# A change to a kernel

A Trainium2 kernel in raw Bass. Each change is traced through the code before it is run; then its result is given, and at the end why.

## The inputs

From the reference program:

~~~python
kernel_name = 'mk_early_fusion_d1_tok_img768_r4_2cabc1'
~~~

The reference program's inputs, by name, type and shape:

~~~text
x: float32 [8, 3, 96, 96]
txt: float32 [8, 512, 192]
L0_tok_W: float32 [192, 768]
L0_tok_b: float32 [192]
L0_attn_Wq: float32 [192, 192]
L0_attn_Wk: float32 [192, 192]
L0_attn_Wv: float32 [192, 192]
L0_attn_Wo: float32 [192, 192]
L0_attn_gammas: float32 [3]
L0_attn_gn_weight: float32 [192]
L0_attn_gn_bias: float32 [192]
L0_ffn_router_w: float32 [16, 192]
L0_ffn_w1: float32 [192, 3072]
L0_ffn_w2: float32 [3072, 192]
~~~

## The kernel

This version passes the check below. Parts that the changes do not touch are left out, as marked.

~~~python
from contextlib import ExitStack
import concourse.bass as bass
from concourse import mybir
F32 = mybir.dt.float32
F32R = mybir.dt.float32r
ALU = mybir.AluOpType
ACT = mybir.ActivationFunctionType
AX = mybir.AxisListType
P = 128
B = 8
D = 192
IMG = 36
TXT = 512
L = IMG + TXT
NT = -(-L // P)
LAST = L - (NT - 1) * P
HALF = L // 2
H = 3
HD = D // H
# ... lines 20 to 25 left out
WIDTH = [LX - I * P for I in range(NT)]
OFF = [sum(WIDTH[:I]) for I in range(NT)]
PW = sum(WIDTH)
E = 16
EW = [128] * 8 + [256] * 8
TILE_E = [e for e in range(E) for _ in range(EW[e] // P)]
NW = len(TILE_E)
# ... lines 33 to 35 left out
W2_PART = NW // 4
CREDIT = 1
QK_W, V_W, O_W, R_W = 512, 256, D, E
AW = QK_W + V_W + O_W + R_W
DECAY_L = 127 + L + 1
def rows(I):
    return P if I < NT - 1 else LAST
def nth(b, per, k):
    return b * per + k
def early_fusion(nc, patches, txt, tok_w, tok_b, gammas, gn_w, gn_b, attn_w, w1, w2, out):
    ctx = ExitStack()
    phase_a, staging = ExitStack(), ExitStack()
    def sb(name, shape, dt=F32, scope=ctx):
        return scope.enter_context(nc.sbuf_tensor(name, shape, dt))
    def sem(name):
        return ctx.enter_context(nc.semaphore(name))
# ... lines 52 to 57 stand in the diff
            return sb(name, shape, dt, staging)
        aw_raw = sg("aw_raw", [P, 2, AW])
        pat, tokw = sg("pat", [P, KT, B * IMG]), sg("tokw", [P, KT, D])
# ... lines 61 to 65 left out
        w1_hi, w1_lo = sb("w1_hi", [P, 2, NW * P], F32R), sb("w1_lo", [P, 2, NW * P], F32R)
        w_raw = sb("w_raw", [P, W2_PART * 256])
        w1_raw = w_raw[:, 0:2 * W1_SHARE].rearrange("p (c n) -> p c n", c=2)
        w2_first = w_raw[:, :].rearrange("p (k n) -> p k n", k=W2_PART)
        def sa(name, shape, dt=F32):
            return sb(name, shape, dt, phase_a)
# ... lines 72 to 86 left out
        lower_count = sa("lower_count", [P, NT])
        xn2 = sa("xn2", [P, NT, 256])
        ot = sa("ot", [P, 2, L])
# ... lines 90 to 96 stand in the diff
        nmr, nmrb = sa("nmr", [P, NT]), sa("nmrb", [P, NT])
        neg_half, zeros = sa("neg_half", [P, NT]), sa("zeros", [P, NT])
        mx = [sa(f"mx{i}", [P, NT]) for i in range(2)]
# ... lines 100 to 110 left out
        chosen, tsum, tinv, comb = sa("chosen", [P, NT, E]), sa("tsum", [P, NT]), sa("tinv", [P, NT]), sa("comb", [P, NT, E])
# ... lines 112 to 121 left out
        w2_hi, w2_lo = sb("w2_hi", [P, NW, P], F32R), sb("w2_lo", [P, NW, P], F32R)
        w2_r = sb("w2_r", [P, NW, P], F32R)
# ... lines 124 to 127 left out
        ld_aw, ld_pat, ld_gam, ld_gn = sem("ld_aw"), [sem("ld_pat0"), sem("ld_pat1")], sem("ld_gam"), sem("ld_gn")
        ld_h0, ld_h = sem("ld_h0"), sem("ld_h")
        consts = sem("consts")
        decay_built, decay_stored, ld_decay = sem("decay_built"), sem("decay_stored"), sem("ld_decay")
        aw_hi_ready, aw_lo_ready = sem("aw_hi_ready"), sem("aw_lo_ready")
        emb_done, emb_copied, embt_done, embt_copied = sem("emb_done"), sem("emb_copied"), sem("embt_done"), sem("embt_copied")
        ln1_var, ln1_rstd, ln1_normed, xn_ready = sem("ln1_var"), sem("ln1_rstd"), sem("ln1_normed"), sem("xn_ready")
        ln2_rstd, ln2_normed = sem("ln2_rstd"), sem("ln2_normed")
        xt_done, xt_ext, xt_hi, xt_lo = sem("xt_done"), sem("xt_ext"), sem("xt_hi"), sem("xt_lo")
        qk_done, qk_hi, qk_lo = sem("qk_done"), sem("qk_hi"), sem("qk_lo")
        v_done, v_copied = sem("v_done"), sem("v_copied")
        s_done, decayed, nm_ready = sem("s_done"), sem("decayed"), sem("nm_ready")
        exp_done, den_ready, probs_ready = sem("exp_done"), sem("den_ready"), sem("probs_ready")
# ... lines 141 to 149 stand in the diff
        phase = sem("phase")
        tick = {n: sem(f"tick_{n}") for n in ("dve", "pool", "pe")}
        ld_w1, ld_w2, w1_split = sem("ld_w1"), sem("ld_w2"), sem("w1_split")
        w2_hi_ready, w2_lo_ready, w2_split = sem("w2_hi_ready"), sem("w2_lo_ready"), sem("w2_split")
        ld_x2, ld_gate = sem("ld_x2"), [sem(f"ld_gate{i}") for i in range(4)]
        up_done, gelu_done, gated, act_hi_ready, act_lo_ready = sem("up_done"), sem("gelu_done"), sem("gated"), sem("act_hi_ready"), sem("act_lo_ready")
        down_done, acc_a_copied, acc_r_copied = sem("down_done"), sem("acc_a_copied"), sem("acc_r_copied")
        outt_done, out_ready, out_stored = sem("outt_done"), sem("out_ready"), sem("out_stored")
# ... lines 158 to 160 left out
        def iterations(eng, body):
            body(0, tail=False, router=False, more=True)
            body(1, tail=True, router=False, more=True)
            with eng.Fori(2, B - 1) as b:
                body(b, tail=True, router=True, more=True)
            body(B - 1, tail=True, router=True, more=False)
        def end_of_phase_a(eng):
            eng.drain().then_inc(phase, 1)
            eng.wait_ge(phase, 5)
        def tokens(ap, b, I):
            return ap[:rows(I), bass.ds(b, 1), I, :].rearrange("p a d -> p (a d)")
        @block.sync
        def _(sp):
            def load_h(b0, b1, s):
# ... lines 175 to 179 left out
                sp.dma_start(h[0:LAST, b0:b1, NT - 1, :], src[:, TXT - LAST:TXT, :].rearrange("b p d -> p b d")).then_inc(s, 16)
# ... lines 181 to 196 left out
            sp.dma_start(decay[:, :, :], shifted[:, :, 0:L]).then_inc(ld_decay, 16)
            def store_x2(u):
                sp.wait_ge(x2_lo, nth(u, 3, 3))
                sp.dma_start(x2_dram[bass.ds(u, 1), :, :].rearrange("a p n -> p (a n)"),
                             x2[:, :, :].rearrange("p c n -> p (c n)").bitcast(F32)).then_inc(x2_stored, 16)
# ... lines 202 to 208 stand in the diff
                sp.dma_start(x2_all[:, b, :, :].bitcast(F32), x2_dram[b].rearrange("p (c n) -> p c n", c=3)).then_inc(ld_x2, 16)
            def body(b, tail, router, more):
                sp.wait_ge(w1_split, nth(b, 1, 1))
                if more:
                    sp.dma_start(w1_raw, w1[:, :, bass.ds((b + 1) * W1_SHARE, W1_SHARE)]).then_inc(ld_w1, 16)
                else:
                    sp.dma_start(w2_first, w2[:, 0:W2_PART, :]).then_inc(ld_w2, 16)
                if router:
                    store_x2(b - 2)
                    store_ct(b - 2)
# ... lines 219 to 221 left out
            sp.wait_ge(x2_stored, CREDIT + 16 * (B - 2))
            load_x2(0)
            sp.wait_ge(ld_w2, 16)
            sp.dma_start(w2_others[:, :, :], w2[:, W2_PART:NW, :]).then_inc(ld_w2, 16)
            load_x2(1)
            sp.wait_ge(o_done, nth(B - 1, 2, 2))
            sp.wait_ge(ct_stored, CREDIT + 16 * (B - 2))
# ... lines 229 to 231 left out
            for b in range(2, B - 3):
                load_x2(b)
# ... lines 234 to 242 stand in the diff
                    last = LAST_OF[(e - 4) % E] + 1
                    sp.wait_ge(gated, nth(b, NW, last) if e >= 4 else nth(b - 1, NW, last))
                    src = comb_dram[bass.ds(b, 1), e, :].rearrange("a n -> (a n)").partition_broadcast(P)
                    sp.dma_start(gate[e % 4][:, :, :].rearrange("p a n -> p (a n)"), src).then_inc(ld_gate[e % 4], 16)
            def store_out(b):
                sp.wait_ge(out_ready, nth(b, 2, 2))
                dst = out[bass.ds(b, 1), :, :].rearrange("a n d -> (a n) d")
# ... lines 250 to 256 stand in the diff
            with sp.Fori(1, B) as b:
                gates(b, 0)
# ... lines 259 to 262 left out
        def _(pool):
            pool.memset(ident[:, :], 0.0)
            pool.drain()
# ... lines 266 to 273 left out
            pool.drain()
            pool.memset(head_mean[0:HD, 0:HD], 1.0 / HD)
            pool.memset(head_mean[HD:P, HD:P], 1.0 / HD)
            pool.drain()
            def rstd_of(b, var_sem, rs, m2, ve, nmean, ready):
                pool.wait_ge(var_sem, nth(b, 1, 1))
                pool.tensor_tensor(rs[:, :], ve[:, :], neg_half[:, :], ALU.pow)
                pool.tensor_tensor(nmean[:, :], zeros[:, :], m2[:, :, 0], ALU.subtract)
                pool.drain()
                pool.tensor_tensor(nmean[:, :], nmean[:, :], rs[:, :], ALU.mult).then_inc(ready, 1)
            def twice(b, normed, dst, ready):
                pool.wait_ge(normed, nth(b, 1, 1))
                apart(pool, "pool")
                pool.tensor_copy(dst[:, :, D:256], dst[:, :, P:D]).then_inc(ready, 1)
            def halve_w1(b):
# ... lines 289 to 297 left out
                pool.drain()
                for c in range(2):
                    last = pool.tensor_tensor(w1_lo[:, c, cols], w1_raw[:, c, :], w1_hi[:, c, cols], ALU.subtract)
                last.then_inc(w1_split, 1)
# ... lines 302 to 304 left out
            def gn_coefficients(t):
                pool.wait_ge(gn_var, nth(t, 1, 1))
                pool.tensor_tensor(grstd[:, :], gvar[:, :], neg_half[:, 0:2], ALU.pow)
                pool.drain()
                pool.tensor_tensor(gscale[:, :], grstd[:, :], gnw[:, :], ALU.mult)
                pool.drain()
                pool.tensor_tensor(gsub[:, :], gtot[:, :, 0], gscale[:, :], ALU.mult)
                pool.drain()
                pool.tensor_tensor(gshift[:, :], gnb[:, :], gsub[:, :], ALU.subtract).then_inc(y_coeff, 1)
            def second_norm(u):
                rstd_of(u, ln2_var, rstdb, mvb, vepsb, nmrb, ln2_rstd)
                twice(u, ln2_normed, xn2, xn2_ready)
            def body(b, tail, router, more):
                if router:
                    second_norm(b - 2)
                if more:
                    rstd_of(b + 1, ln1_var, rstd, mv, veps, nmr, ln1_rstd)
# ... lines 322 to 324 left out
                if more:
                    twice(b + 1, ln1_normed, xn, xn_ready)
# ... lines 327 to 333 stand in the diff
                part = slice(q * W2_PART, (q + 1) * W2_PART)
                src = w2_others[:, (q - 1) * W2_PART:q * W2_PART, :]
                pool.tensor_copy(w2_hi[:, part, :], src[:, :, 0:P])
                pool.tensor_copy(w2_r[:, part, :], src[:, :, P:256])
                pool.drain()
                pool.tensor_tensor(w2_lo[:, part, :], src[:, :, 0:P], w2_hi[:, part, :], ALU.subtract)
                pool.tensor_tensor(w2_r[:, part, HD:P], src[:, :, P + HD:256], w2_r[:, part, HD:P],
                                   ALU.subtract).then_inc(w2_split, 1)
        @block.scalar
        def _(sc_eng):
            a = sc_eng
            def copy(dst, src):
                return a.activation(dst, src, ACT.Copy)
            a.wait_ge(ld_aw, 16)
            copy(aw_hi[:, :, :], aw_raw[:, :, :]).then_inc(aw_hi_ready, 1)
# ... lines 349 to 357 stand in the diff
                last.then_inc(normed, 1)
            def x_hi(b):
                a.wait_ge(xt_ext, nth(b, 2, 1))
                copy(xa_hi[:, :], psf[:, 0:LX]).then_inc(xt_hi, 1)
                a.wait_ge(xt_ext, nth(b, 2, 2))
                copy(xb[:, :], psf[:, 1024:1024 + LX]).then_inc(xt_hi, 1)
# ... lines 364 to 373 left out
            def qk_round(b, tiles):
                for i, (dst, bank) in enumerate(((q01_hi, 6), (k01_hi, 4), (q2, 0), (k2_hi, 2))):
# ... lines 376 to 378 left out
                    copy(two(dst[:, :]), halves(bank)).then_inc(qk_hi, 1)
            def v_copy(b, parts):
                for i, (bank, t0, n) in enumerate(((5, 0, 2), (4, 2, 2), (3, 4, 1))):
# ... lines 382 to 387 left out
                    copy(v[:r, t0:t0 + n, P + HD:3 * P], src[:, :, HD:256]).then_inc(v_copied, 1)
# ... lines 389 to 417 left out
            def o_copy(b, i):
                a.wait_ge(o_done, nth(b, 2, i + 1))
                if i == 0 and not (isinstance(b, int) and b == 0):
                    a.wait_ge(y_lo, nth(b - 1, 2, 1))
                tail = 64 * i
                copy(ot[:, i, 0:512], ps[:, 6, :])
                copy(ot[:, i, 512:L], ps[:, 7, tail:tail + LAST]).then_inc(o_copied, 1)
# ... lines 425 to 432 left out
            def x2_round(t, bank):
                a.wait_ge(x2t_done, nth(t, 3, 1))
                a.wait_ge(x2_stored, CREDIT + 16 * t)
                copy(x2[:, 0, 512:L], ps[:, bank, X2_AT:X2_AT + LAST])
                copy(x2[:, 2, 512:L], ps[:, bank, X2_AT + 64:X2_AT + 64 + LAST]).then_inc(x2_hi, 1)
                a.wait_ge(x2t_done, nth(t, 3, 2))
                copy(x2[:, 0, 0:512], ps[:, 6, :]).then_inc(x2_hi, 1)
                a.wait_ge(x2t_done, nth(t, 3, 3))
                copy(x2[:, 2, 0:512], ps[:, 7, :]).then_inc(x2_hi, 1)
            def logits_copy(t):
                a.wait_ge(lg_done, nth(t, 1, 1))
                copy(lt[:, 0:L].rearrange("p (a n) -> p a n", a=2), ps[0:E, 6:8, 0:HALF]).then_inc(lt_copied, 1)
            def logits_exp(t):
                a.wait_ge(l_sub, nth(t, 1, 1))
                a.activation(lexp[:, :, :], lsub[:, :, :], ACT.Exp).then_inc(l_exp, 1)
            def comb_copy(t, bank):
# ... lines 449 to 455 stand in the diff
                if tail:
                    scale_probs(t)
# ... lines 458 to 460 left out
                if router:
                    norm_apply(u, rstdb, nmrb, ln2_rstd, xn2, ln2_normed)
# ... lines 463 to 502 left out
            def drain(t, u):
                scale_probs(t)
                pt_copy(t, 2)
                o_copy(t, 1)
                for i in range(2):
                    y_round(t, i)
# ... lines 509 to 522 stand in the diff
            x_hi(0)
# ... lines 524 to 531 stand in the diff
                    a.wait_ge(act_lo_ready, nth(b, NW, k - 2))
                a.activation(act[k % 3][:, :, :], ps[:, 2 * (k % 2):2 * (k % 2) + 2, 0:HALF],
                             ACT.Gelu_apprx_tanh).then_inc(gelu_done, 1)
            def act_round(b, k):
# ... lines 536 to 538 left out
                copy(act_hi[k % 3][:, :, :], act[k % 3][:, :, :]).then_inc(act_hi_ready, 1)
            def ffn(b, more):
# ... lines 541 to 544 left out
                if more:
                    gelu(b + 1, 0)
                act_round(b, NW - 1)
                if more:
                    act_round(b + 1, 0)
                    gelu(b + 1, 1)
                a.wait_ge(down_done, nth(b, NW, NW))
                copy(out_a[:, :].rearrange("p (a n) -> p a n", a=2), ps[:, 4:6, 0:HALF]).then_inc(acc_a_copied, 1)
# ... lines 553 to 560 stand in the diff
                ffn(b, True)
            ffn(B - 1, False)
        @block.vector
        def _(dve):
            dve.memset(drow[:, :, :], 0.0)
            dve.drain()
# ... lines 567 to 571 left out
            while n < L - 1:
                m = min(n, L - 1 - n)
                dve.drain()
# ... lines 575 to 583 left out
            def norm_stats(b, s6, m2, ve, signal):
                norm_parts(b, s6)
                dve.drain()
                norm_join(s6, m2, ve, signal)
            def norm_parts(b, s6, tiles=range(NT)):
                for I in tiles:
                    dve.bn_stats(s6[:rows(I), I, :], tokens(h, b, I))
            def norm_join(s6, m2, ve, signal):
                for I in range(NT):
                    dve.bn_aggr(m2[:rows(I), I, :], s6[:rows(I), I, :])
                dve.drain()
                dve.tensor_scalar(ve[:, :], m2[:, :, 1], EPS, None, ALU.add).then_inc(signal, 1)
# ... lines 596 to 602 left out
            dve.drain()
# ... lines 604 to 612 left out
            def score_padding():
                for t in (0, 1):
                    dve.memset(sc[t][:, :], NEG)
                dve.drain()
                for t in (0, 1):
                    for I in range(1, NT):
                        at = OFF[I] + WIDTH[I] - (NT - 1)
                        dve.memset(sc[t][:, at:at + I], 0.0)
            def sub(dst, src, hi):
                return dve.tensor_tensor(dst, src, hi, ALU.subtract)
# ... lines 623 to 626 left out
            def x_ext(b):
                for i, bank in enumerate((0, 2)):
                    dve.wait_ge(xt_done, nth(b, 2, i + 1))
                    dve.memset(ps[:, bank + 1, LAST:SUMS], 0.0)
                    dve.tensor_reduce(ps[:, bank + 1, SUMS:KEY_LAST],
                                      ps[:, bank, :].rearrange("p (t n) -> p t n", n=P), AX.X, ALU.add).then_inc(xt_ext, 1)
            def x_lo(b, chunks=(0, 1)):
                for c in chunks:
                    dve.wait_ge(xt_hi, nth(b, 2, c + 1))
                    if c == 0:
                        sub(xa_lo[:, :], psf[:, 0:LX], xa_hi[:, :]).then_inc(xt_lo, 1)
                    else:
                        sub(xb[HD:P, :], psf[HD:P, 1024:1024 + LX], xb[HD:P, :]).then_inc(xt_lo, 1)
            def qk_rest(b, tiles):
                for i, (dst, hi, bank) in enumerate(((q01_lo, q01_hi, 6), (k01_lo, k01_hi, 4), (q2, q2, 0), (k2_lo, k2_hi, 2))):
# ... lines 642 to 645 left out
                    sub(two(dst[p0:P, :]), halves(bank, p0), two(hi[p0:P, :])).then_inc(qk_lo, 1)
            def apply_decay(b, hh):
                s = hh % 2
                for I in range(NT):
# ... lines 650 to 653 left out
                    dst, tab = sc[s][:r, OFF[I]:OFF[I] + n], decay[:r, hh, 0:n]
                    if I == 0:
                        dst, tab, src = two(dst), two(tab), ps[:, 0:2, 0:HALF]
# ... lines 657 to 663 left out
                    if I in (0, NT - 1):
                        dve.drain()
                        cols = slice(0, 1) if I == 0 else slice(1, NT)
                        dve.tensor_scalar(nm[s][:, cols], mx[s][:, cols], -1.0, None, ALU.mult).then_inc(nm_ready, 1)
            def normalise(b, hh):
# ... lines 669 to 671 left out
                dve.drain()
                dve.tensor_tensor(den[s][:, :], den[s][:, :], row_sum[s][:, :], ALU.add)
                dve.drain()
# ... lines 675 to 677 left out
                dve.drain()
                for I in range(2 if hh == 2 else 0, NT):
                    t = pr[s][:rows(I), OFF[I]:OFF[I] + WIDTH[I]]
# ... lines 681 to 688 stand in the diff
                for i in range(2):
                    dve.bn_aggr(gmv[:, i, :], gst[:, i, :])
                dve.drain()
                dve.tensor_tensor(gtmp[:, :], gmv[:, :, 0], gmv[:, :, 0], ALU.mult)
                dve.drain()
                dve.tensor_tensor(gmv[:, :, 1], gmv[:, :, 1], gtmp[:, :], ALU.add).then_inc(gn_part, 1)
            def gn_variance(t):
                dve.wait_ge(gn_sum, nth(t, 1, 1))
                dve.tensor_copy(gtot[:, :, :], ps[:, 2, GN_AT:GN_AT + 4].rearrange("p (i k) -> p i k", i=2))
                dve.drain()
                dve.tensor_tensor(gtmp[:, :], gtot[:, :, 0], gtot[:, :, 0], ALU.mult)
                dve.drain()
                dve.tensor_tensor(gvar[:, :], gtot[:, :, 1], gtmp[:, :], ALU.subtract)
                dve.drain()
                dve.tensor_scalar(gvar[:, :], gvar[:, :], 0.0, EPS, ALU.max, ALU.add).then_inc(gn_var, 1)
            def y_rest(t):
                for i, (p0, lo, hi) in enumerate(((0, y01_lo, y01_hi), (HD, y2, y2))):
                    dve.wait_ge(y_hi, nth(t, 2, i + 1))
                    sub(lo[p0:P, :], ot[p0:P, i, :], hi[p0:P, :]).then_inc(y_lo, 1)
            def add_attention(t, banks, parts=(0, 1, 2)):
                for i in parts:
                    bank, t0, n = banks[i], 2 * i, (2, 2, 1)[i]
                    r = P if n == 2 else LAST
                    dve.wait_ge(wo_done, nth(t, 3, i + 1))
                    dst = h[:r, bass.ds(t, 1), t0:t0 + n, :].rearrange("p a t d -> p (a t) d")
                    src = ps[:r, bank, 0:256 * n].rearrange("p (t d) -> p t d", t=n)[:, :, 0:D]
                    dve.tensor_tensor(dst, src, dst, ALU.add).then_inc(wo_added, 1)
                dve.drain()
# ... lines 717 to 729 left out
            def router_shift(t):
                dve.wait_ge(lgn_done, nth(t, 1, 1))
                logits = ps[:, 2, LG_AT:LG_AT + NT * E].rearrange("p (t e) -> p t e", t=NT)
                dve.tensor_reduce(lmax[:, :], logits, AX.X, ALU.max)
                dve.drain()
                dve.tensor_tensor(lsub[:, :, :], logits, wide(lmax[:, :], E), ALU.subtract).then_inc(l_sub, 1)
            def router_choose(t):
# ... lines 737 to 740 left out
                dve.drain()
# ... lines 742 to 744 left out
                dve.drain()
                dve.reciprocal(tinv[:, :], tsum[:, :])
                dve.tensor_scalar(left[:, :, :], left[:, :, :], 0.0, None, ALU.is_lt)
                dve.drain()
                dve.tensor_tensor(chosen[:, :, :], left[:, :, :], lexp[:, :, :], ALU.mult)
                dve.drain()
                dve.tensor_tensor(comb[:, :, :], chosen[:, :, :], wide(tinv[:, :], E), ALU.mult).then_inc(comb_ready, 1)
            def body(b, tail, router, more):
# ... lines 753 to 762 left out
                if router:
                    dve.drain()
# ... lines 765 to 785 left out
                if more:
                    x_ext(b + 1)
                    if tail:
                        add_attention(t, (6, 7, 4), (0,))
                    x_lo(b + 1, (0,))
                    if tail:
                        add_attention(t, (6, 7, 4), (1,))
                    x_lo(b + 1, (1,))
                    if tail:
                        add_attention(t, (6, 7, 4), (2,))
# ... lines 796 to 810 stand in the diff
                router_shift(t)
                router_choose(t)
            score_padding()
            x_ext(0)
            x_lo(0)
# ... lines 816 to 824 stand in the diff
                dve.wait_ge(ld_gate[e % 4], 16 * (b * (E // 4) + e // 4 + 1))
                dve.tensor_tensor(act[k % 3][:, :, :], act[k % 3][:, :, :], gate[e % 4][:, :, :],
                                  ALU.mult).then_inc(gated, 1)
            def act_rest(b, k):
                dve.wait_ge(act_hi_ready, nth(b, NW, k + 1))
                sub(act_lo[k % 3][:, :, :], act[k % 3][:, :, :], act_hi[k % 3][:, :, :]).then_inc(act_lo_ready, 1)
            def ffn(b, more):
                weigh(b, 2)
# ... lines 833 to 846 left out
                for r, t0, n, bank in ((P, 0, NT - 1, 4), (LAST, NT - 1, 1, 5)):
# ... lines 848 to 851 left out
                    last = dve.tensor_tensor(hb[:, :, 0:P], main, hb[:, :, 0:P], ALU.add)
                last.then_inc(out_ready, 1)
                for hb, rest, part in groups:
                    dve.tensor_tensor(part, rest[:, :, HD:P], hb[:, :, P:D], ALU.add)
                dve.drain()
                for hb, rest, part in groups:
                    last = dve.tensor_tensor(hb[:, :, P:D], rest[:, :, 0:HD], part, ALU.add)
                last.then_inc(out_ready, 1)
# ... lines 860 to 867 stand in the diff
                ffn(b, True)
            ffn(B - 1, False)
        @block.tensor
        def _(pe):
            def mm(dst, w, x, start, stop):
                return pe.matmul(dst, w, x, start=start, stop=stop)
            def series(dst, pairs):
                for i, (w, x) in enumerate(pairs):
                    last = mm(dst, w, x, i == 0, i == len(pairs) - 1)
                return last
# ... lines 878 to 887 left out
            for b in range(B):
                at = (b % 2) * D
# ... lines 890 to 895 left out
            def x_transpose(b):
                pe.wait_ge(xn_ready, nth(b, 1, 1))
                if not isinstance(b, int) or b:
                    pe.wait_ge(decayed, nth(b - 1, NT * H, NT * H))
                for c in range(2):
                    for I in range(NT):
                        r = rows(I)
                        bank, at = (2 * c, I * P) if I < NT - 1 else (2 * c + 1, 0)
                        last = pe.transpose(ps[:, bank, at:at + r], xn[:r, I, c * P:(c + 1) * P], ident[:r, :r])
                    last.then_inc(xt_done, 1)
            def qk(b, tail, router):
                for tile, bank in ((0, 6), (1, 4), (2, 0), (3, 2)):
                    if tile == 0 and tail:
                        pe.wait_ge(o_copied, nth(b - 1, 2, 1))
                        if router:
                            pe.wait_ge(wo_added, nth(b - 2, 3, 2))
                    if tile == 1 and router:
                        pe.wait_ge(wo_added, nth(b - 2, 3, 3))
                    ah, al, bh, bl = weights(tile * P, (tile + 1) * P)
                    passes = ((ah, xa_hi, xt_hi, 1), (al, xa_hi, None, 0), (ah, xa_lo, xt_lo, 1), (bh, xb, xt_lo, 2), (bl, xb, None, 0))
# ... lines 916 to 921 left out
            def values(b, tail):
                ah, al, bh, bl = weights(QK_W, QK_W + V_W)
                for I in range(NT):
# ... lines 925 to 933 left out
                    bank, at = (5 - I // 2, (I % 2) * 256) if I < NT - 1 else (3, 0)
# ... lines 935 to 938 left out
            def scores(b, hh, tail, router):
# ... lines 940 to 945 left out
                for I in range(NT):
                    if hh == 0 and I < 2:
                        pe.wait_ge(qk_lo, nth(b, 4, 3 + I))
                    elif hh and I in (0, 1, 2):
                        k = (hh - 1) * NT + (1, 2, NT)[I]
                        pe.wait_ge(decayed, nth(b, NT * H, k))
                        if hh == 2 and I == 1 and router:
                            pe.wait_ge(l_sub, nth(b - 2, 1, 1))
                        if hh == 2 and I == 1 and tail:
                            pe.wait_ge(gn_var, nth(b - 1, 1, 1))
# ... lines 956 to 963 left out
                    else:
                        parts = [(ps[:r, 3, S_AT[I]:S_AT[I] + n], I * P, L)]
                    for dst, m0, m1 in parts:
                        last = series(dst, [(a_[g, q], b_[g, m0:m1]) for a_, b_ in pairs])
                    if I in (0, 1, 4):
                        last.then_inc(s_done, 1)
            def gn_sums(t, head):
                if head:
                    pe.wait_ge(decayed, nth(t + 1, NT * H, NT + 2))
                pe.wait_ge(gn_part, nth(t, 1, 1))
# ... lines 974 to 988 stand in the diff
                s = hh % 2
                def tile(dst, I, J):
                    n = P if J < NT - 1 else KEY_LAST
                    r, at = rows(I), OFF[I] + (J - I) * P
                    return pe.transpose(dst, pr[s][:r, at:at + n], ident[:r, :r])
                for g in groups:
                    if g == 0:
                        pe.wait_ge(probs_ready, nth(b, H, hh + 1))
                        if hh == 2:
                            pe.wait_ge(probs_scaled, nth(b, 1, 1))
                        for I in range(NT - 1):
                            last = tile(ps[:KEY_LAST, 5, I * P:(I + 1) * P], I, NT - 1)
                    elif g == 1:
                        tile(ps[:KEY_LAST, 4, 0:LAST], NT - 1, NT - 1)
                        for I in range(3):
                            last = tile(ps[:, 4, 64 + I * P:64 + (I + 1) * P], I, 2)
                    elif g == 2:
                        pe.wait_ge(pt_copied, nth(b, 4 * H, 4 * hh + 1))
                        for I in range(4):
                            last = tile(ps[:, 5, I * P:(I + 1) * P], I, 3)
                    else:
                        pe.wait_ge(pt_copied, nth(b, 4 * H, 4 * hh + 2))
                        for I in range(2):
                            tile(ps[:, 4, I * P:(I + 1) * P], I, 1)
                        last = tile(ps[:, 4, 2 * P:3 * P], 0, 0)
                    last.then_inc(pt_done, 1)
            def attend(b, hh):
                first, last_head = hh != 1, hh != 0
                tail = 64 if hh == 2 else 0
                cols = slice(hh * P, (hh + 1) * P)
                pe.wait_ge(pt_copied, nth(b, 4 * H, 4 * hh + 2))
                mm(ps[:, 6, :], v[:KEY_LAST, 4, cols], pt[:KEY_LAST, 0, :], first, False)
                mm(ps[:, 7, tail:tail + LAST], v[:KEY_LAST, 4, cols], pt[:KEY_LAST, 1, 0:LAST], first, last_head)
                mm(ps[:, 6, 0:3 * P], v[:, 2, cols], pt[:, 1, 64:64 + 3 * P], False, False)
                pe.wait_ge(pt_copied, nth(b, 4 * H, 4 * hh + 3))
                mm(ps[:, 6, :], v[:, 3, cols], pt[:, 2, :], False, False)
                pe.wait_ge(pt_copied, nth(b, 4 * H, 4 * hh + 4))
                mm(ps[:, 6, 0:2 * P], v[:, 1, cols], pt[:, 3, 0:2 * P], False, False)
# ... lines 1027 to 1034 stand in the diff
                last.then_inc(x2t_done, 1)
                for c, bank in ((0, 6), (1, 7)):
                    for I in range(NT - 1):
                        last = pe.transpose(ps[:, bank, I * P:(I + 1) * P], xn2[:, I, c * P:(c + 1) * P], ident[:, :])
                    last.then_inc(x2t_done, 1)
            def logits(u):
                ah, al, bh, bl = weights(QK_W + V_W + O_W, AW)
                pe.wait_ge(x2_lo, nth(u, 3, 3))
                for n, bank in ((0, 6), (1, 7)):
                    c = slice(n * HALF, (n + 1) * HALF)
                    last = series(ps[0:E, bank, 0:HALF],
                                  [(ah, x2[:, 0, c]), (al, x2[:, 0, c]), (ah, x2[:, 1, c]), (bh, x2[:, 2, c]), (bl, x2[:, 2, c])])
                last.then_inc(lg_done, 1)
            def logits_transpose(u, head):
                pe.wait_ge(lt_copied, nth(u, 1, 1))
                if head:
                    pe.wait_ge(decayed, nth(u + 2, NT * H, NT + 2))
                apart(pe, "pe")
                for I in range(NT):
                    at = LG_AT + I * E
                    last = pe.transpose(ps[:, 2, at:at + E], lt[:, I * P:(I + 1) * P], ident[0:E, 0:E])
                last.then_inc(lgn_done, 1)
            def comb_transpose(u, first):
                pe.wait_ge(comb_ready, nth(u, 1, 1))
                for I in range(NT):
                    bank, at = (first, I * P) if I < NT - 1 else (first + 1, 0)
                    last = pe.transpose(ps[0:E, bank, at:at + P], comb[:, I, :], ident[:, :])
                last.then_inc(ct_done, 1)
            def body(b, tail, router, more):
                t, u = b - 1, b - 2
                qk(b, tail, router)
                if tail:
                    pe.wait_ge(qk_lo, nth(b, 4, 2))
                    probs_transpose(t, 2, (0, 1))
                scores(b, 0, tail, router)
                if tail:
                    probs_transpose(t, 2, (2, 3))
                    pe.wait_ge(qk_lo, nth(b, 4, 1))
                    attend(t, 2)
                scores(b, 1, tail, router)
# ... lines 1075 to 1081 stand in the diff
                if router:
                    logits(u)
                probs_transpose(b, 0, (2, 3))
                if router:
                    logits_transpose(u, True)
                if tail:
                    gn_sums(t, True)
                pe.wait_ge(v_copied, nth(b, 3, 3))
                if tail and not router:
                    pe.wait_ge(o_copied, nth(t, 2, 2))
# ... lines 1092 to 1095 left out
                probs_transpose(b, 1, (2, 3))
                attend(b, 1)
                if more:
                    x_transpose(b + 1)
                if not more:
                    pe.wait_ge(decayed, nth(b, NT * H, NT * H))
                if router:
                    comb_transpose(u, 4 if more else 0)
# ... lines 1104 to 1135 stand in the diff
                if k >= 2 or not isinstance(b, int) or b:
                    pe.wait_ge(gelu_done, nth(b, NW, k - 1))
                w = slice(k * P, (k + 1) * P)
                for n in parts:
                    def x(c):
                        return x2_all[:, bass.ds(b, 1), c, n * HALF:(n + 1) * HALF].rearrange("p a n -> p (a n)")
                    last = series(ps[:, 2 * (k % 2) + n, 0:HALF],
                                  [(w1_hi[:, 0, w], x(0)), (w1_lo[:, 0, w], x(0)), (w1_hi[:, 0, w], x(1)),
# ... lines 1144 to 1149 stand in the diff
                    pe.wait_ge(w2_lo_ready, 1)
                elif isinstance(b, int) and b == 0 and k % W2_PART == 0:
                    pe.wait_ge(w2_split, k // W2_PART)
# ... lines 1153 to 1156 left out
                for n in range(2):
                    mm(ps[:, 4 + n, 0:HALF], w2_hi[:, k, :], hi[:, n, :], first, False)
# ... lines 1159 to 1166 left out
            def ffn(b, more):
# ... lines 1168 to 1173 left out
                if more:
                    up(b + 1, 2, (0,))
                pe.wait_ge(acc_a_copied, nth(b, 1, 1))
                pe.wait_ge(acc_r_copied, nth(b, 1, 1))
                for I in range(NT):
                    r = rows(I)
                    bank, at = (4, I * P) if I < NT - 1 else (5, 0)
                    pe.transpose(ps[:r, bank, at:at + P], out_a[:, I * P:I * P + r], ident[:, :])
                    last = pe.transpose(ps[:r, bank + 2, at:at + P], out_r[:, I * P:I * P + r], ident[:, :])
                last.then_inc(outt_done, 1)
# ... lines 1184 to 1195 stand in the diff
S_AT = {2: 0, 3: L - 2 * P, 4: (L - 2 * P) + (L - 3 * P)}
def _stack(np, wt):
# ... lines 1198 to 1230 left out
~~~

## The check

Each version is built for the chip and then run in the instruction-level simulator with its race detector on. The run must end, and the outputs must be finite and agree with the reference within bounds. A version can fail by a data race, a semaphore race, a deadlock, NaN or inf, wrong values, a read of memory that it has not written, or a refusal by the build. The simulator fills memory that was never written with NaN and refuses most reads of bytes that still belong to an earlier tile. The race detector takes semaphore waits and drains, with what follows from them, as order. Queue order serves between TensorE's matmuls and transposes, except in the row-tile case below; on another engine it does not order a compute instruction's write after an earlier compute instruction's read, whatever the distance. It also counts as data races, when nothing orders them, two engines on one PSUM bank and 32-partition quadrant, reads included; two matmuls from different row tiles of one tiling mode into one bank and quadrant; and two Pool instructions in which different Q7 cores both read or both write the same 16 partitions, the cores being counted from each operand's start partition. A wait on an engine's compute instruction covers its earlier compute instructions. Most reads of SBUF or PSUM bytes last written under another tensor's name are refused, padding included.

## Change 1, to the kernel above

~~~diff
--- before.py
+++ after.py
@@ -52,6 +52,7 @@
     with ctx:
         h = sb("h", [P, B, NT, D])
         ident = sb("ident", [P, P])
+        ct = sb("ct", [E, L])
         ps = ctx.enter_context(nc.psum_tensor("ps", [P, 8, 512], F32))
         psf = ps[:, :, :].rearrange("p b n -> p (b n)")
         def sg(name, shape, dt=F32):
@@ -90,7 +91,6 @@
         y01_hi, y01_lo, y2 = sa("y01_hi", [P, L], F32R), sa("y01_lo", [P, L], F32R), sa("y2", [P, L], F32R)
         x2 = sa("x2", [P, 3, L], F32R)
         lt = sa("lt", [E, NT * P])
-        ct = sa("ct", [E, NT * P])
         st6, mv, veps = sa("st6", [P, NT, 6]), sa("mv", [P, NT, 2]), sa("veps", [P, NT])
         rstd = sa("rstd", [P, NT])
         st6b, mvb, vepsb, rstdb = sa("st6b", [P, NT, 6]), sa("mvb", [P, NT, 2]), sa("vepsb", [P, NT]), sa("rstdb", [P, NT])
@@ -141,9 +141,10 @@
         probs_scaled = sem("probs_scaled")
         pt_done, pt_copied = sem("pt_done"), sem("pt_copied")
         o_done, o_copied = sem("o_done"), sem("o_copied")
-        gn_part, gn_sum, gn_var, gn_rstd = sem("gn_part"), sem("gn_sum"), sem("gn_var"), sem("gn_rstd")
+        gn_part, gn_sum, gn_var = sem("gn_part"), sem("gn_sum"), sem("gn_var")
         y_coeff, y_hi, y_lo = sem("y_coeff"), sem("y_hi"), sem("y_lo")
         wo_done, wo_added, ln2_var, xn2_ready = sem("wo_done"), sem("wo_added"), sem("ln2_var"), sem("xn2_ready")
+        last_normed = sem("last_normed")
         x2t_done, x2_hi, x2_lo, x2_stored = sem("x2t_done"), sem("x2_hi"), sem("x2_lo"), sem("x2_stored")
         lg_done, lt_copied, lgn_done, l_sub, l_exp = sem("lg_done"), sem("lt_copied"), sem("lgn_done"), sem("l_sub"), sem("l_exp")
         comb_ready, ct_done, ct_copied, ct_stored = sem("comb_ready"), sem("ct_done"), sem("ct_copied"), sem("ct_stored")
@@ -202,7 +203,7 @@
             def store_ct(u):
                 sp.wait_ge(ct_copied, CREDIT + nth(u, 1, 1))
                 sp.dma_start(comb_dram[bass.ds(u, 1), :, :].rearrange("a e n -> e (a n)"),
-                             ct[:, 0:L]).then_inc(ct_stored, 16)
+                             ct[:, :]).then_inc(ct_stored, 16)
             def load_x2(b):
                 if b:
                     sp.wait_ge(ld_x2, 16 * b)
@@ -234,9 +235,7 @@
             store_x2(B - 2)
             store_ct(B - 2)
             store_x2(B - 1)
-            store_ct(B - 1)
             sp.wait_ge(x2_stored, CREDIT + 16 * B)
-            sp.wait_ge(ct_stored, CREDIT + 16 * B)
             end_of_phase_a(sp)
             def gates(b, first, end=E):
                 for e in range(first, end):
@@ -250,7 +249,9 @@
                 src = h[:, bass.ds(b, 1), :, :].rearrange("p a t d -> p (a t) d")
                 sp.dma_start(dst[0:(NT - 1) * P, :].rearrange("(t p) d -> p t d", p=P), src[:, 0:NT - 1, :]).then_inc(out_stored, 16)
                 sp.dma_start(dst[(NT - 1) * P:L, :], src[0:LAST, NT - 1, :]).then_inc(out_stored, 16)
+            store_ct(B - 1)
             gates(0, 4)
+            sp.wait_ge(ct_stored, CREDIT + 16 * B)
             sp.wait_ge(w2_split, NW // W2_PART - 1)
             for b in range(B - 3, B):
                 load_x2(b)
@@ -327,7 +328,7 @@
             iterations(pool, body)
             gn_coefficients(B - 1)
             second_norm(B - 2)
-            second_norm(B - 1)
+            rstd_of(B - 1, ln2_var, rstdb, mvb, vepsb, nmrb, ln2_rstd)
             end_of_phase_a(pool)
             pool.wait_ge(ld_w2, 32)
             for q in range(1, NW // W2_PART):
@@ -349,9 +350,9 @@
             a.wait_ge(emb_done, 1)
             a.activation(emb[:, 0, :], ps[:, 0, 0:B * IMG], ACT.Identity, bias=tokb[:, 0:1])
             a.activation(emb[0:HD, 1, :], ps[0:HD, 1, 0:B * IMG], ACT.Identity, bias=tokb[0:HD, 1:2]).then_inc(emb_copied, 1)
-            def norm_apply(b, rs, nmean, rs_ready, dst, normed):
+            def norm_apply(b, rs, nmean, rs_ready, dst, normed, tiles=range(NT)):
                 a.wait_ge(rs_ready, nth(b, 1, 1))
-                for I in range(NT):
+                for I in tiles:
                     r = rows(I)
                     last = a.activation(dst[:r, I, 0:D], tokens(h, b, I), ACT.Identity, bias=nmean[:r, I:I + 1],
                                         scale=rs[:r, I:I + 1])
@@ -449,7 +450,7 @@
                 a.wait_ge(ct_done, nth(t, 1, 1))
                 a.wait_ge(ct_stored, CREDIT + 16 * t)
                 copy(ct[:, 0:512], ps[0:E, bank, :])
-                copy(ct[:, 512:NT * P], ps[0:E, bank + 1, 0:P]).then_inc(ct_copied, 1)
+                copy(ct[:, 512:L], ps[0:E, bank + 1, 0:LAST]).then_inc(ct_copied, 1)
             def body(b, tail, router, more):
                 t, u = b - 1, b - 2
                 qk_round(b, (0,))
@@ -509,14 +510,14 @@
                     y_whole(t, i)
                 norm_apply(u, rstdb, nmrb, ln2_rstd, xn2, ln2_normed)
                 x2_round(u, 4)
-                norm_apply(t, rstdb, nmrb, ln2_rstd, xn2, ln2_normed)
+                norm_apply(t, rstdb, nmrb, ln2_rstd, xn2, last_normed, range(DVE_TILES, NT))
                 logits_copy(u)
                 logits_exp(u)
                 x2_round(t, 4)
                 logits_copy(t)
-                comb_copy(u, 0)
                 logits_exp(t)
-                comb_copy(t, 4)
+                comb_copy(u, 4)
+                comb_copy(t, 6)
             for s in (x2_stored, ct_stored, ct_copied):
                 a.sem_inc(s, CREDIT)
             norm_apply(0, rstd, nmr, ln1_rstd, xn, ln1_normed)
@@ -524,8 +525,6 @@
             iterations(a, body)
             drain(B - 1, B - 2)
             end_of_phase_a(a)
-            copy(w2_hi[:, 0:W2_PART, :], w2_first[:, :, 0:P])
-            copy(w2_r[:, 0:W2_PART, :], w2_first[:, :, P:256]).then_inc(w2_hi_ready, 1)
             def gelu(b, k):
                 a.wait_ge(up_done, nth(b, NW, k + 1))
                 if k >= 3 or not isinstance(b, int) or b:
@@ -553,8 +552,10 @@
                 if more:
                     act_round(b + 1, 1)
             gelu(0, 0)
+            gelu(0, 1)
+            copy(w2_hi[:, 0:W2_PART, :], w2_first[:, :, 0:P])
+            copy(w2_r[:, 0:W2_PART, :], w2_first[:, :, P:256]).then_inc(w2_hi_ready, 1)
             act_round(0, 0)
-            gelu(0, 1)
             act_round(0, 1)
             ffn(0, True)
             with a.Fori(1, B - 1) as b:
@@ -681,8 +682,8 @@
                     last = dve.tensor_scalar(t, t, inv_den[s][:rows(I), I:I + 1], None, ALU.mult)
                 last.then_inc(probs_ready, 1)
             def gn_partial(t):
-                dve.wait_ge(o_copied, nth(t, 2, 2))
                 for i in range(2):
+                    dve.wait_ge(o_copied, nth(t, 2, i + 1))
                     for j in range(2):
                         dve.bn_stats(gst[:, i, 6 * j:6 * j + 6], ot[:, i, j * HALF:(j + 1) * HALF])
                 dve.drain()
@@ -796,15 +797,28 @@
                 normalise(b, 2)
                 if not more:
                     add_attention(t, (6, 7, 3))
+            def norm_last(t):
+                dve.wait_ge(ln2_rstd, nth(t, 1, 1))
+                for I in range(NT):
+                    r = rows(I)
+                    for to, f0, f1 in ((0, 0, D), (D, P, D)):
+                        if to or I < DVE_TILES:
+                            last = dve.tensor_scalar(xn2[:r, I, to:to + f1 - f0], tokens(h, t, I)[:, f0:f1], rstdb[:r, I:I + 1],
+                                                     nmrb[:r, I:I + 1], ALU.mult, ALU.add)
+                last.then_inc(last_normed, 1)
             def drain(t, u):
                 gn_partial(t)
                 gn_variance(t)
                 norm_stats(u, st6b, mvb, vepsb, ln2_var)
                 y_rest(t)
-                add_attention(t, (0, 1, 3))
+                for i, tiles in enumerate(((0, 1), (2, 3), (4,))):
+                    add_attention(t, (0, 1, 3), (i,))
+                    norm_parts(t, st6b, tiles)
+                dve.drain()
                 dve.wait_ge(ln2_rstd, nth(u, 1, 1))
-                norm_stats(t, st6b, mvb, vepsb, ln2_var)
+                norm_join(st6b, mvb, vepsb, ln2_var)
                 x2_rest(u, 4)
+                norm_last(t)
                 router_shift(u)
                 x2_rest(t, 4)
                 router_choose(u)
@@ -816,9 +830,6 @@
             iterations(dve, body)
             drain(B - 1, B - 2)
             end_of_phase_a(dve)
-            dve.wait_ge(w2_hi_ready, 1)
-            sub(w2_lo[:, 0:W2_PART, :], w2_first[:, :, 0:P], w2_hi[:, 0:W2_PART, :])
-            sub(w2_r[:, 0:W2_PART, HD:P], w2_first[:, :, P + HD:256], w2_r[:, 0:W2_PART, HD:P]).then_inc(w2_lo_ready, 1)
             def weigh(b, k):
                 e = TILE_E[k]
                 dve.wait_ge(gelu_done, nth(b, NW, k + 1))
@@ -860,8 +871,11 @@
                 if more:
                     act_rest(b + 1, 1)
             weigh(0, 0)
+            weigh(0, 1)
+            dve.wait_ge(w2_hi_ready, 1)
+            sub(w2_lo[:, 0:W2_PART, :], w2_first[:, :, 0:P], w2_hi[:, 0:W2_PART, :])
+            sub(w2_r[:, 0:W2_PART, HD:P], w2_first[:, :, P + HD:256], w2_r[:, 0:W2_PART, HD:P]).then_inc(w2_lo_ready, 1)
             act_rest(0, 0)
-            weigh(0, 1)
             act_rest(0, 1)
             ffn(0, True)
             with dve.Fori(1, B - 1) as b:
@@ -974,15 +988,18 @@
                 mm(ps[:, 2, GN_AT:GN_AT + 4], head_mean[:, :], gmv[:, :, :].rearrange("p i k -> p (i k)"), True, True).then_inc(gn_sum, 1)
             def project(t, last_free, banks):
                 ah, al, bh, bl = weights(QK_W + V_W, QK_W + V_W + O_W)
-                pe.wait_ge(y_lo, nth(t, 2, 2))
+                pe.wait_ge(y_lo, nth(t, 2, 1))
                 for I in range(NT):
                     if I == NT - 1 and last_free:
                         pe.wait_ge(*last_free)
                     r = rows(I)
                     c = slice(I * P, I * P + r)
                     bank, at = banks[I // 2], (I % 2) * 256
-                    last = series(ps[:r, bank, at:at + D],
-                                  [(y01_hi[:, c], ah), (y01_hi[:, c], al), (y01_lo[:, c], ah), (y2[:, c], bh), (y2[:, c], bl)])
+                    passes = ((y01_hi, ah), (y01_hi, al), (y01_lo, ah), (y2, bh), (y2, bl))
+                    for i, (y, w) in enumerate(passes):
+                        if I == 0 and i == 3:
+                            pe.wait_ge(y_lo, nth(t, 2, 2))
+                        last = mm(ps[:r, bank, at:at + D], y[:, c], w, i == 0, i == len(passes) - 1)
                     if I in (1, 3, 4):
                         last.then_inc(wo_done, 1)
             def probs_transpose(b, hh, groups=(0, 1, 2, 3)):
@@ -1027,8 +1044,8 @@
                 last = mm(ps[:, 6, 0:P], v[:, 0, cols], pt[:, 3, 2 * P:3 * P], False, last_head)
                 if last_head:
                     last.then_inc(o_done, 1)
-            def x2_transpose(u, bank1):
-                pe.wait_ge(xn2_ready, nth(u, 1, 1))
+            def x2_transpose(u, bank1, ready):
+                pe.wait_ge(*ready)
                 apart(pe, "pe")
                 for c in range(2):
                     last = pe.transpose(ps[:, bank1, X2_AT + 64 * c:X2_AT + 64 * c + LAST], xn2[:LAST, NT - 1, c * P:(c + 1) * P], ident[:LAST, :LAST])
@@ -1075,7 +1092,7 @@
                 if router:
                     pe.wait_ge(o_copied, nth(t, 2, 2))
                     pe.wait_ge(decayed, nth(b, NT * H, NT + 1))
-                    x2_transpose(u, 1)
+                    x2_transpose(u, 1, (xn2_ready, nth(u, 1, 1)))
                 values(b, tail)
                 pe.wait_ge(v_copied, nth(b, 3, 2))
                 probs_transpose(b, 0, (0, 1))
@@ -1104,32 +1121,6 @@
                 if tail and more:
                     pe.wait_ge(o_copied, nth(b, 2, 1))
                     project(t, (ct_copied, CREDIT + nth(u, 1, 1)) if router else None, (6, 7, 4))
-            def drain(t, u):
-                pe.wait_ge(o_copied, nth(t, 2, 1))
-                project(u, None, (6, 7, 3))
-                probs_transpose(t, 2)
-                pe.wait_ge(wo_added, nth(u, 3, 3))
-                attend(t, 2)
-                gn_sums(t, False)
-                pe.wait_ge(ct_copied, CREDIT + nth(u - 1, 1, 1))
-                project(t, None, (0, 1, 3))
-                pe.wait_ge(o_copied, nth(t, 2, 2))
-                x2_transpose(u, 4)
-                logits(u)
-                pe.wait_ge(gn_var, nth(t, 1, 1))
-                logits_transpose(u, False)
-                x2_transpose(t, 4)
-                logits(t)
-                pe.wait_ge(wo_added, nth(t, 3, 3))
-                comb_transpose(u, 0)
-                pe.wait_ge(l_sub, nth(u, 1, 1))
-                logits_transpose(t, False)
-                comb_transpose(t, 4)
-            x_transpose(0)
-            iterations(pe, body)
-            drain(B - 1, B - 2)
-            end_of_phase_a(pe)
-            pe.wait_ge(w1_split, B)
             def up(b, k, parts=(0, 1)):
                 if k == 0 and 0 in parts:
                     pe.wait_ge(ld_x2, 16 * (b + 1))
@@ -1144,6 +1135,35 @@
                                    (w1_hi[:, 1, w], x(2)), (w1_lo[:, 1, w], x(2))])
                 if 1 in parts:
                     last.then_inc(up_done, 1)
+            def drain(t, u):
+                pe.wait_ge(o_copied, nth(t, 2, 1))
+                project(u, None, (6, 7, 3))
+                probs_transpose(t, 2)
+                pe.wait_ge(wo_added, nth(u, 3, 3))
+                attend(t, 2)
+                gn_sums(t, False)
+                pe.wait_ge(ct_copied, CREDIT + nth(u - 1, 1, 1))
+                project(t, None, (0, 1, 3))
+                pe.wait_ge(o_copied, nth(t, 2, 2))
+                x2_transpose(u, 4, (xn2_ready, nth(u, 1, 1)))
+                logits(u)
+                pe.wait_ge(gn_var, nth(t, 1, 1))
+                logits_transpose(u, False)
+                x2_transpose(t, 4, (last_normed, 2))
+                logits(t)
+                pe.wait_ge(l_sub, nth(u, 1, 1))
+                logits_transpose(t, False)
+                comb_transpose(u, 4)
+                pe.wait_ge(w1_split, B)
+                pe.wait_ge(wo_added, nth(t, 3, 3))
+                up(0, 0)
+                pe.wait_ge(l_sub, nth(t, 1, 1))
+                up(0, 1)
+                comb_transpose(t, 6)
+            x_transpose(0)
+            iterations(pe, body)
+            drain(B - 1, B - 2)
+            end_of_phase_a(pe)
             def down(b, k):
                 pe.wait_ge(act_lo_ready, nth(b, NW, k + 1))
                 if isinstance(b, int) and b == 0 and k == 0:
@@ -1184,12 +1204,13 @@
                 if more:
                     up(b + 1, 2, (1,))
                     up(b + 1, 3)
-            for k in range(4):
-                up(0, k)
+            up(0, 2)
+            up(0, 3)
             ffn(0, True)
             with pe.Fori(1, B - 1) as b:
                 ffn(b, True)
             ffn(B - 1, False)
+DVE_TILES = 2
 LG_AT = L - P
 GN_AT = LG_AT + NT * E
 X2_AT = 320
~~~

### Trace

1. The diff, hunk by hunk.
 - `ct` becomes `[E, L]` in `ctx`, out of `phase_a`.
 - `gn_rstd` goes and `last_normed` comes.
 - `store_ct` reads all of `ct`. `store_ct(B - 1)` and its wait move past the phase barrier on SP.
 - Pool drops `twice` for the last batch.
 - `norm_apply` gets `tiles`. `comb_copy` copies `LAST` columns.
 - The ACT drain normalises tiles 2..4 for the last batch, runs `logits_exp(t)` before both `comb_copy` calls, and uses banks 4,5 and 6,7.
 - The w2_hi copies follow two gelus.
 - `gn_partial` waits per half. `norm_last` is new on DVE, and the DVE drain splits its statistics. The w2_lo subtractions come later.
 - `project` waits for `y_lo` in two steps.
 - `x2_transpose` takes its wait as an argument.
 - The PE drain moves `comb_transpose` later and adds `up(0, 0)` and `up(0, 1)`.

2. `ct` shape. L = 36+512 = 548, LAST = 36, so 512:548 matches 36 columns. Every column DMA reads is written under that name. Growth is 2192 bytes in `ctx`, and `phase_a` loses 2560. For the second phase the visible names give, in bytes per partition: h 30720, ident 512, ct 2192, w1 49152, w_raw 6144, w2 36864, x2_all about 52608, act/hi/lo about 19728, gate 8768, outputs about 4384. That is near 211072 against about 212800. The declarations of several of these are left out, as is where they overlay each other, so no total can be formed.

3. `store_ct(B - 1)` after the barrier. It waits for `ct_copied` >= 1+8 = 9. ACT's `comb_copy(t)` waits for `ct_stored` >= 1+16*7 = 113, given by `store_ct(B - 2)`, which SP issues before the barrier. There is no cycle, and the two stores are not in flight together. `gates(0, 4)` reads row 0 of `comb_dram`, and the wait for 129 precedes the later batches. `ct` outlives `phase_a`.

4. Last normalisation. ACT writes `xn2` tiles 2..4, columns 0:192. DVE writes tiles 0,1 columns 0:192 and columns 192:256 of all five tiles from h columns 128:192. These are disjoint and complete. Each adds 1 to `last_normed`; PE waits for 2. The last old readers of `xn2` are the transposes of u: ACT passed `x2_round(u, 4)`, which waits for `x2t_done` 3. DVE's `x2_rest(u, 4)` is left out, but ACT writes x2_hi for u before it, and `norm_last` also waits for `ln2_rstd` of t. The formula h*rstd + nmr equals the ACT form.

5. Statistics. May `norm_parts(t)` overwrite `st6b` while `bn_aggr` of u reads it? `norm_join` drains after `bn_aggr`, which closes it. `mvb` and `vepsb` are rewritten after `dve.wait_ge(ln2_rstd, nth(u, 1, 1))`. `rstdb` is rewritten by Pool only after `twice(u)` waited for `ln2_normed`. `add_attention` ends in a drain before each `norm_parts`.

6. `gn_partial` half 0 reads `ot[:, 0]` after `o_copied` 2t+1, which follows both copies of that half. `project` uses y01 after `y_lo` 1 and `y2` only from pass 3, after `y_lo` 2; later tiles come after it on PE.

7. `up(0, 0)` writes banks 0,1. The last readers are the additions of `project(t, None, (0, 1, 3))`, covered by `wo_added` 24. `up(0, 1)` writes banks 2,3. Bank 3 is covered by 24, bank 2 by `l_sub` 8. `x2_all[0]` is waited for through `ld_x2` 16, and `w1_split` reaches 8 in Pool's body. For k 0,1 at b 0 there is no gelu wait, and none is needed.

8. Combination banks. Banks 4,5: `logits(t)` waited for `x2_lo` 24, and `attend` for all pt copies. Banks 6,7: `logits_transpose(t)` waited for `lt_copied` 8. ACT reads the same banks, 4 for u and 6 for t. The first `down` comes after the barrier.

9. The `comb` buffer is single. DVE's `router_choose(u)` writes it, PE's `comb_transpose(u, 4)` reads it, and DVE's `router_choose(t)` writes it again with `dve.tensor_tensor(comb[:, :, :], chosen...)`. What orders that second write after PE's read?
 Before the change there were two paths. PE ran `comb_transpose(u, 0)` ahead of `logits_transpose(t, False)`, so `lgn_done` 8, awaited in `router_shift(t)`, covered it. ACT ran `comb_copy(u, 0)`, which waits for `ct_done` 7, ahead of `logits_exp(t)`.
 Now PE runs `logits_transpose(t, False)` and then `comb_transpose(u, 4)`, so `lgn_done` 8 says nothing about the read. ACT runs `logits_exp(t)` and then `comb_copy(u, 4)`, so `l_exp` 8 says nothing either. The chain is PE lgn_done 8, DVE l_sub 8, ACT l_exp 8, DVE comb write. PE's read follows the chain's first link only in its own queue, with nothing back to DVE. The DVE drain has no other wait there: `router_shift(t)` and `router_choose(t)` stand directly after `router_choose(u)`.
 The first lines of `router_choose` are left out. Printed lines show no `ct_done` wait on DVE, and the old order never needed one.

10. Is the drain free of a cycle? `router_choose(u)` needs `l_exp` 7, which ACT gives before `x2_round(t, 4)`. `logits_transpose(t)` needs `l_sub` 7, given earlier. `comb_transpose(u)` needs `comb_ready` 7, which comes before `l_sub` 8. `up(0, 1)` needs `l_sub` 8, and DVE reaches it. `comb_transpose(t, 6)` needs `comb_ready` 8. Everything proceeds.

11. `lsub` and `lexp`. The shift of t comes after `router_choose(u)`, which has to use `lexp` of u. `logits_exp(t)` waits for `l_sub` 8, after DVE's reads. These are ordered; only `comb` lost its edge.

12. Second phase. ACT runs gelu 0, gelu 1, the w2_hi copies, then round 0. DVE runs weigh 0, weigh 1, w2_lo, then rest 0. PE runs up 2 after `gelu_done` 1 and up 3 after 2. SP waited for `ld_w2` 16 before the barrier, so `w2_first` is loaded. No cycle appears.

13. Weighing. The sole fault found is the write-after-read on `comb` between PE's transposes of batch 6 and DVE's write of batch 7. Both former paths were cut by the two reorderings. A detector working on waits would report it even where timing keeps the bytes right. A wait in the unprinted head of `router_choose`, or the unseen space total, could alter this. The forecast is a data race.

Verdict before the run: it fails with a data race (chance of passing: 27 in 100).

### Result

The version failed with a data race.

~~~text
RaceCondition: Single-core race (core 0)
WRITE(comb) without proper synchronization with prior op READ(comb) which is PE instruction #1955, but this WRITE is only synchronized with PE instructions through #1954.
Prior Instruction I-4507 :  PE Matmult wait:S[comb_ready]>=7 out=[dt.float32@ps_set+2048:[[4096, 16], [1, 128]]] in=[dt.float32@ident_set:[[128, 128], [1, 128]], dt.float32@comb_set:[[80, 128], [1, 16]]] start_tensor_calc=True stop_tensor_calc=True is_transpose=True tile_size=(128, 32) tile_position=(0, 0) 
Current Instruction I-2688 : DVE TensorTensor out=[dt.float32@comb_set:[[80, 128], [1, 80]]] in=[dt.float32@chosen_set:[[80, 128], [1, 80]], dt.float32@tinv_set:[[5, 128], [1, 5], [0, 16]]] op=AluOpType.mult  update:S[comb_ready]++1
~~~

## Trying a fix

Step 9 found this: PE #1955, waiting for `comb_ready` >= 7, begins `comb_transpose(u, 4)`; DVE's write of `comb` in `router_choose(t)` is ordered only through #1954. A DVE wait for `ct_done` 7 supplies the missing edge and keeps the new PE and ACT orders.

~~~diff
--- before.py
+++ after.py
@@ -824,4 +824,5 @@
                 router_choose(u)
                 router_shift(t)
+                dve.wait_ge(ct_done, nth(u, 1, 1))
                 router_choose(t)
             score_padding()
~~~

`ct_done` reaches 7 with the last transpose of batch 6, so the wait covers all five reads of `comb`. PE needs only `comb_ready` 7, already given, after `logits_transpose(t, False)`, so no cycle arises. The eighth increment follows `comb_ready` 8, hence the wait. No memory is added. The remaining risk is a second fault hidden behind this one, in left-out lines or in the second phase; the printed banks and counts show none. Chance of passing: 87 in 100.

The patched version passed the check.

The run confirms that the wait for `ct_done` 7 closes the only fault the check still met; the patched version was not run on a chip. The patch cures the fault. It gives up the overlap of the first steps of `router_choose(t)` with PE's transposes of batch 6, since only the last step rewrites `comb`. Moving `comb_transpose(u, 4)` ahead of `logits_transpose(t, False)` could also mend it, untried.

## Why change 1 failed

The check's statement decides the case: DVE's write needs a path of waits or drains from PE's earlier read. Before the change, the two orders that step 9 names gave that path.

The Trainium skill's architecture overview calls unsynchronised concurrent access a real hazard. On a chip nothing enforces the order, though PE's reads need little more than `comb_ready` 7 while DVE has a long chain to run. Damage to bytes was not tested.

The trace in hindsight. The forecast was right, and step 9 decided it. Recounted values hold: `ct_done` 7, `l_exp` 8, `wo_added` 24, `ct_stored` 113, and 211072 bytes for the listed names. The `x2t_done` 3 of step 4 and the `y_lo` 1 and 2 of step 6 count within one batch: for u in `x2_round(u, 4)` the wait is for 21, and for t in `project` the waits are for 15 and 16.

The doubt about the unprinted head of `router_choose` is settled: no wait there covers PE's read. The wait for `l_exp` on which the old path through ACT rests stands in left-out lines; the old path through `lgn_done` 8 is printed. The build gave a program, which settles the space doubt of step 2. Step 4 rested partly on the left-out `x2_rest`. The patched version, differing by the one wait, bears out the closures of steps 3 to 8 and 10 to 12 in the simulator.

To carry over. When a change moves a consumer's read of a single buffer behind another instruction of its queue, check whether the semaphore on that other instruction was what ordered the buffer's next write, and list every path through the other engines that the same change reorders.
